# A change to a kernel

A Trainium2 kernel in raw Bass. Each change is traced through the code before it is run; then its result is given, and at the end why.

## The inputs

From the reference program:

~~~python
kernel_name = 'mk_xattn_ffn_d1_seqx_r4_ab06d1'
~~~

The reference program's inputs, by name, type and shape:

~~~text
x: float32 [4, 1024, 256]
ctx_1024: float32 [4, 64, 256]
mask_Bx1xSxS2_ik1: int32 [4, 1, 1024, 64]
L0_xattn_Wq: float32 [256, 256]
L0_xattn_bq: float32 [256]
L0_xattn_Wk: float32 [256, 16]
L0_xattn_bk: float32 [16]
L0_xattn_Wv: float32 [256, 16]
L0_xattn_bv: float32 [16]
L0_xattn_Wo: float32 [256, 256]
L0_xattn_bo: float32 [256]
L0_ffn_mix_kernel: float32 [3, 256]
L0_ffn_W1: float32 [9, 256, 64]
L0_ffn_b1: float32 [9, 64]
L0_ffn_W2: float32 [9, 64, 256]
L0_ffn_b2: float32 [9, 256]
L0_ffn_Wo1: float32 [256, 64]
L0_ffn_bo1: float32 [64]
L0_ffn_Wo2: float32 [64, 9]
L0_ffn_bo2: float32 [9]
L0_ffn_gamma: float32 [256]
L0_ffn_beta: float32 [256]
~~~

## The kernel

This version passes the check below. Parts that the changes do not touch are left out, as marked.

~~~python
from contextlib import ExitStack
import numpy as np
import concourse.bass as bass
from concourse import mybir
F32 = mybir.dt.float32
F32R = mybir.dt.float32r
BF16 = mybir.dt.bfloat16
I32 = mybir.dt.int32
ALU = mybir.AluOpType
ACT = mybir.ActivationFunctionType
AX = mybir.AxisListType
P = 128
B, S, D = 4, 1024, 256
SK = 64
H, DK = 16, 16
NPATH, DM = 9, 64
CH = 512
NJ = S // CH
NT = CH // P
KD = D // P
NPAIR = H // 2
NM = 5
# ... lines 23 to 33 left out
C_LO = C_IO + NPATH
# ... lines 35 to 41 left out
def constants():
# ... lines 43 to 60 left out
    c[:, C_IO:C_IO + NPATH] = np.arange(NPATH) - NPATH
    return c
def layer_program(nc, x, ctx, mask, Wq, bq, Wk, bk, Wv, bv, Wo, bo, mixk, W1, b1, W2, b2,
                  Wo1, bo1, Wo2, bo2, gamma, beta, consts, out):
    with ExitStack() as stack:
# ... lines 66 to 73 left out
        w1h, w1l = sb("w1h", [P, KD, NM * P], F32R), sb("w1l", [P, KD, NM * P], F32R)
        w2h, w2l = sb("w2h", [P, NM, D], F32R), sb("w2l", [P, NM, D], F32R)
        wo = sb("wo", [P, KD, D])
        wo2 = sb("wo2", [P, NPATH])
# ... lines 78 to 85 left out
        bo2s = sb("bo2s", [P, NPATH])
# ... lines 87 to 98 left out
        xin = sb("xin", [P, NJ, NT, D])
# ... lines 100 to 113 left out
        ctx_in = e[0:SK, 0:2, :].rearrange("p a (b d) -> p (a b) d", d=D)
# ... lines 115 to 124 left out
        hs = sb("hs", [P, NM, CH])
# ... lines 126 to 128 left out
        wq32 = h4s[:, :].rearrange("p (c n) -> p c n", c=KD)
        hs_flat = hs[:, :, :].rearrange("p m t -> p (m t)")
        w1_32 = hs_flat[:, 0:KD * NM * P].rearrange("p (c n) -> p c n", c=KD)
        w2_32 = hs_flat[:, KD * NM * P:KD * NM * P + NM * D].rearrange("p (m n) -> p m n", m=NM)
# ... lines 133 to 135 left out
        oh = sb("oh", [P, NT, DM], BF16)
# ... lines 137 to 148 left out
        s_ctx, s_wk, s_wq = sem("context_loaded"), sem("key_value_weights_loaded"), sem("wq_loaded")
        s_bq = sem("bq_loaded")
        s_wo_in, s_wf = sem("wo_loaded"), sem("ffn_weights_loaded")
        s_x = [sem(f"x_loaded{j}") for j in range(NJ)]
# ... lines 153 to 155 left out
        s_wqh, s_wql, s_w1h, s_w1l = sem("wq_hi"), sem("wq_lo"), sem("w1_hi"), sem("w1_lo")
        s_w2h, s_w2l, s_ones = sem("w2_hi"), sem("w2_lo"), sem("b2_selector_ones")
# ... lines 158 to 162 left out
        s_ln2v, s_ln2r, s_ln2b, s_ln2 = sem("ln2_var"), sem("ln2_rstd"), sem("ln2_bias"), sem("ln2_done")
# ... lines 164 to 171 left out
        s_nmh, s_nm = sem("negmax_hi"), sem("negmax_split")
# ... lines 173 to 191 left out
        def at(b, per_row, n):
            return b * per_row + n
        xr = x.rearrange("b (j k p) d -> p b j k d", p=P, k=NT)
# ... lines 195 to 215 left out
        class Usual(Path):
# ... lines 217 to 224 left out
            def h(self, m, rows=slice(0, P)):
                return hs[rows, m, :]
            def selected(self, m, r):
                return hs[0:r, m, :] if m < 4 else h4s[0:r, :]
# ... lines 229 to 237 left out
        class Last(Path):
            uses = ["h4", "h0", "h1", "gate", "h2", "h3", "rep0", "rep1", "rep2", "rep3", "rep4", "w2a", "w2b"]
            banks = {"h4": 4, "h0": 0, "h1": 1, "h2": 2, "h3": 3, "gate": 5, "rep0": 0, "rep1": 1, "rep2": 2, "rep3": 3,
                     "rep4": 4, "w2a": 5, "w2b": 0}
            first = 0
            tanh = 1
            def count(self, b, j, per, n):
                return n
            def bank(self, j, use):
                return self.banks[use]
            def h(self, m, rows=slice(0, P)):
                return e[rows, m, :]
            def selected(self, m, r):
                return e[0:r, m, :] if m < 4 else e[0:r, 5, :]
            def hi(self, m, r):
                return lhh[0:r, m, :] if m < 4 else xTh[0:r, 0, :]
            def lo(self, m, r):
                return qr[0:r, m, :] if m < KD else lhl[0:r, m - KD, :] if m < 4 else xTl[0:r, 0, :]
            def x(self, k):
                return xh2[:, 1, k, :]
        usual, last = Usual(s_f, s_fa, s_fv, s_hh, s_hl), Last(s_lf, s_lfa, s_lfv, s_lhh, s_lhl)
        behind = BehindSteps(s_f, s_fa, s_fv, s_hh, s_hl)
        last_y = xin[:, 1]
        def rows_of(m):
            return P if m < 4 else DM + NPATH
        block = stack.enter_context(nc.Block())
        @block.sync
# ... lines 265 to 272 stand in the diff
                sp.wait_ge(s_ln1, at(b, NJ, j + 1))
                if (b, j) == (0, 0):
                    sp.wait_ge(s_ln1d, 1)
                sp.wait_ge(s_xb, at(b, NJ, j + 1))
                sp.dma_start(xin[:, j], xr[:, b + 1, j]).then_inc(s_x[j], 16)
                sp.wait_ge(s_mb, at(b, NJ, j + 1))
                sp.dma_start(min_[:, j], mr[:, b + 1, j]).then_inc(s_m[j], 16)
            def store(b, j):
                sp.wait_ge(s_yo, 1 + at(b, NJ, j + 1))
                sp.dma_start(outr[:, b, j], y[:, :, :]).then_inc(s_out[j], 16)
            def load_ffn_weights():
                for c in range(KD):
                    load(w1_32[:, c, 0:NPATH * DM].rearrange("p (n m) -> p n m", n=NPATH),
                         W1[:, c * P:(c + 1) * P, :].rearrange("n p m -> p n m"), s_wf)
                load(w1_32[:, :, NPATH * DM:], Wo1.rearrange("(c p) m -> p c m", p=P), s_wf)
                load(w2_32[:, 0:4, :], W2[0:8].rearrange("(t a) m d -> (a m) t d", a=2), s_wf)
                load(w2_32[0:DM, 4, :], W2[8], s_wf)
                load(w2_32[DM:DM + NPATH, 4, :], b2, s_wf)
                load(wo2[DM:, :], Wo2, s_wf)
                load(b1s[:, 0:4], b1[0:8].rearrange("(t a) m -> (a m) t", a=2), s_wf)
                load(b1s[0:DM, 4:5], b1[8].rearrange("(m o) -> m o", o=1), s_wf)
                load(b1s[DM:, 4:5], bo1.rearrange("(m o) -> m o", o=1), s_wf)
                load(bo2s[:, :], row_broadcast(bo2, NPATH), s_wf)
                load(mks[:, :, :], mixk.rearrange("t (c p) -> p t c", p=P), s_wf)
                load(gms[:, :], row_broadcast(gamma, D), s_wf)
                load(bts[:, :], row_broadcast(beta, D), s_wf)
            load(xin[:, 1], xr[:, 0, 1], s_x[1])
            load(min_[:, 1], mr[:, 0, 1], s_m[1])
            load(cst[:, C_E:], consts[:, C_E:C_CST], s_cst)
            load(bc32, consts[:, C_BC:].rearrange("p (c n) -> p c n", c=KD), s_bc32)
            load(bos[:, :], row_broadcast(bo, D), s_wo_in)
            load(wo[:, :, :], Wo.rearrange("(c p) n -> p c n", p=P), s_wo_in)
# ... lines 305 to 322 left out
        def _(pe):
# ... lines 324 to 331 left out
            def context_transposed():
                pe.wait_ge(s_ident, 16)
                pe.wait_ge(s_ctx, 16)
                for b in range(B):
                    for k in range(KD):
                        i = (k * B + b) * SK
                        mm = nc.tensor.transpose(ps[:, 3, i:i + SK], ctx_in[:, b, k * P:(k + 1) * P], ident[0:SK, 0:SK])
# ... lines 339 to 380 left out
            def wq(b, j, bank, first_f=False):
                pe.wait_ge(s_xTl, at(b, NJ, j + 1))
                if first_f:
                    pe.wait_ge(s_x1, at(b, 2 * NJ, 2 * j - 2))
                elif bank == 0:
                    pe.wait_ge(s_x2T, at(b, NJ * KD, (j - 1) * KD))
                for m in range(KD):
                    ms = slice(m * P, (m + 1) * P)
                    two_pass(ps[:, bank + m, :], (lambda k: wqh[:, k, ms], lambda k: wql[:, k, ms]), lambda k: xTh[:, k, :])
                    third_pass(ps[:, bank + m, :], lambda k: wqh[:, k, ms], lambda k: xTl[:, k, :]).then_inc(s_qp, 1)
# ... lines 391 to 414 left out
            def negmax_transposed(b, j, bank, n):
                pe.wait_ge(s_nm, at(b, NJ, j + 1))
# ... lines 417 to 421 left out
            def scores_transposed(b, j, t, front):
                if t == 0:
                    if front:
                        pe.wait_ge(s_mT, at(b, NJ, j + 2))
                    else:
                        pe.wait_ge(s_nT, at(b, NJ, j + 1))
                    pe.wait_ge(s_q, at(b, NJ * KD, (j + 1) * KD))
                    pe.wait_ge(s_km, at(b, 3, 2))
                    pe.wait_ge(s_mx, at(b, NJ * NT, (j + 1) * NT))
                for g in range(4):
                    if t and g % 2 == 0:
                        pe.wait_ge(s_e, at(b, NJ * 4, j * 4 + g // 2 + 1))
                    nc.tensor.matmul(ps[:, 2 + g, :], kst[quarter(g), :], q[quarter(g), t, :], start=True, stop=False)
                for g in (0, 2, 1, 3):
                    r = half_rows(g // 2)
                    nc.tensor.matmul(ps[:, 2 + g, :], mask_ident[r, 0:P], mT[r, j, :], start=False, stop=False)
                if t == 0:
                    pe.wait_ge(s_nT, at(b, NJ, j + 1))
                for g in range(4):
                    nc.tensor.matmul(ps[:, 2 + g, :], max_rows[quarter(g), t * P:(t + 1) * P], nmT[quarter(g), :],
                                     start=False, stop=True).then_inc(s_st, 1)
# ... lines 443 to 474 left out
            def t2(b, j, bank=0):
                pe.wait_ge(s_x1, at(b, 2 * NJ, 2 * (j + 1)))
                pe.wait_ge(s_ln2, at(b, NJ, j + 1))
                for c in range(KD):
                    for k in range(NT):
                        mm = nc.tensor.transpose(ps[:, bank + c, k * P:(k + 1) * P], xh2[:, j, k, c * P:(c + 1) * P], ident)
                    mm.then_inc(s_x2p, 1)
            def take_slot(b, j, use, L):
                if L is last:
# ... lines 484 to 486 left out
                    elif use[:3] == "rep":
                        pe.wait_ge(L.s_fa, min(int(use[3]) + 2, NFA))
                    elif use == "w2a":
                        pe.wait_ge(L.s_fv, 1)
                    elif use == "w2b":
# ... lines 492 to 504 left out
            def w1(b, j, m, L=usual):
# ... lines 506 to 508 left out
                two_pass(o, (lambda k: w1h[:, k, ms], lambda k: w1l[:, k, ms]), lambda k: xmh[:, k, js])
                pe.wait_ge(s_xml, at(b, NJ * KD, (j + 1) * KD))
                third_pass(o, lambda k: w1h[:, k, ms], lambda k: xml[:, k, js]).then_inc(L.s_f, 1)
            def gate(b, j, L=usual):
                o = take_slot(b, j, "gate", L)
                pe.wait_ge(L.s_fa, L.read_by_act(b, j, L.tanh))
                for k in range(NT):
                    mm = nc.tensor.matmul(o[:, k * NPATH:(k + 1) * NPATH], thT[DM:, k * P:(k + 1) * P],
                                          wo2[DM:, :], start=True, stop=True)
                mm.then_inc(L.s_f, 1)
            def rep(b, j, m, L=usual):
# ... lines 520 to 522 left out
                for k in range(NT):
                    ks = slice(k * P, (k + 1) * P)
                    for a in range(2):
                        p = 2 * m + a
                        if p < NPATH:
                            sel = oh[:, k, p:p + 1].broadcast_to([P, DM])
                            mm = nc.tensor.matmul(o[a * DM:(a + 1) * DM, ks], sel, ident_b, start=True, stop=True)
                        else:
                            mm = nc.tensor.matmul(o[DM:, ks], oh[:, k, :], ident_b,
                                                  start=True, stop=True)
                mm.then_inc(L.s_f, 1)
            def w2_product(b, j, k, terms, L=usual):
                if k % 2 == 0 and terms == "hi":
                    take_slot(b, j, ("w2a", "w2b")[k // 2], L)
                o = ps[:, L.bank(j, ("w2a", "w2b")[k // 2]), (k % 2) * D:(k % 2 + 1) * D]
                ks = slice(k * P, (k + 1) * P)
                for m in range(NM):
                    r = rows_of(m)
                    if terms == "hi":
                        if k == 0:
                            pe.wait_ge(L.s_hh, L.count(b, j, NM, m + 1))
                        nc.tensor.matmul(o, L.hi(m, r)[:, ks], w2h[0:r, m, :], start=(m == 0), stop=False)
                        nc.tensor.matmul(o, L.hi(m, r)[:, ks], w2l[0:r, m, :], start=False, stop=False)
                    else:
                        if k == 0:
                            pe.wait_ge(L.s_hl, L.first + L.count(b, j, NM, m + 1))
                        mm = nc.tensor.matmul(o, L.lo(m, r)[:, ks], w2h[0:r, m, :], start=False, stop=(m == NM - 1))
                if k % 2 == 1 and terms == "lo":
                    mm.then_inc(L.s_f, 1)
            def w2_tiles(b, j, tiles, L=usual):
                for k in tiles:
                    w2_product(b, j, k, "hi", L)
                    w2_product(b, j, k, "lo", L)
            def step(n, front, f, after, late=None):
                banks = banks_for_max(n, f)
# ... lines 558 to 570 stand in the diff
                    wq(*front, fb)
                if not n:
                    values()
                if f:
                    w1(*f, 1)
                    gate(*f)
                if n:
                    pv(*n, front, f)
                if f:
                    rep(*f, 0)
                    w1(*f, 2)
                    w1(*f, 3)
                elif front:
                    scores_for_max(*front, 0, banks)
                    scores_for_max(*front, 1, banks)
                if not n:
                    t1(*after, 6, 1)
                if n:
                    spread(*n)
                if f:
                    rep(*f, 1)
                    if front:
                        scores_for_max(*front, 0, banks)
                    rep(*f, 2)
                    if front:
                        scores_for_max(*front, 1, banks)
# ... lines 597 to 604 stand in the diff
                    rep(*f, 3)
                    if front:
                        scores_for_max(*front, 2, banks)
                    rep(*f, 4)
                if n:
                    project_out(*n, (2, 3))
                if f and front:
                    scores_for_max(*front, 3, banks)
                if f:
                    w2_tiles(*f, (0, 1))
                    w2_tiles(*f, (2, 3))
                if front:
                    negmax_transposed(*front, 3 if f else 6 if n else 0, n)
                if after and n and not f:
                    t1(*after, 6)
                if f:
                    t2(*n)
                if after and f:
                    t1(*after, 0)
            context_transposed()
            t1(0, 0, 6)
            keys()
            pe.wait_ge(s_wqh, 1)
            pe.wait_ge(s_wql, 1)
            pe.wait_ge(s_rows, 16)
            step(None, (0, 0), None, (0, 1))
            pe.wait_ge(s_cst, 16)
# ... lines 632 to 635 left out
            for done in (s_w1h, s_w1l, s_w2h, s_w2l):
# ... lines 637 to 639 left out
                step((r, 1), (r + 1, 0), (r - 1, 1), (r + 1, 1))
            step((B - 1, 0), (B - 1, 1), (B - 2, 0), None)
            step((B - 1, 1), None, (B - 2, 1), None)
            f0, f1 = (B - 1, 0), (B - 1, 1)
            w1(*f0, 0, behind)
            w1(*f0, 4, behind)
            w1(*f0, 1, behind)
            gate(*f0, behind)
            w1(*f0, 2, behind)
            w1(*f0, 3, behind)
            rep(*f0, 0, behind)
            rep(*f0, 1, behind)
            w1(*f1, 4, last)
            rep(*f0, 2, behind)
            w1(*f1, 0, last)
            rep(*f0, 3, behind)
            w1(*f1, 1, last)
            rep(*f0, 4, behind)
            gate(*f1, last)
            w1(*f1, 2, last)
            w1(*f1, 3, last)
            for m in range(NM):
                rep(*f1, m, last)
            w2_tiles(*f0, range(NT), behind)
            w2_tiles(*f1, range(NT), last)
        @block.scalar
# ... lines 666 to 678 stand in the diff
            def split_ffn_weights():
                act.wait_ge(s_wf, 16 * WF_LOADS)
                nc.scalar.activation(w1h[:, :, :], w1_32, ACT.Copy).then_inc(s_w1h, 1)
                nc.scalar.activation(w2h[:, 0:4, :], w2_32[:, 0:4, :], ACT.Copy)
                r = DM + NPATH
                nc.scalar.activation(w2h[0:r, 4, :], w2_32[0:r, 4, :], ACT.Copy).then_inc(s_w2h, 1)
            def mask_copy(b, j, mask_bank):
                act.wait_ge(s_mTp, at(b, NJ, j + 1))
                nc.scalar.activation(mT[:, j, :], bf16_bank(mask_bank), ACT.Copy).then_inc(s_mT, 1)
            def copies_t1(b, j, bank, first=False, mask_bank=2):
                if not first:
                    act.wait_ge(s_st, at(b, NJ * NPAIR, (j - 1) * NPAIR))
                    mask_copy(b, j, mask_bank)
                act.wait_ge(s_qp, at(b, NJ * KD, j * KD))
                for c in range(KD):
                    act.wait_ge(s_xTp, at(b, NJ * KD, j * KD + c + 1))
                    nc.scalar.activation(xTh[:, c, :], ps[:, bank + c, :], ACT.Copy).then_inc(s_xTh, 1)
                if first:
                    mask_copy(b, j, mask_bank)
            def q_copy(b, j, bank):
                if (b, j) == (0, 0):
                    act.wait_ge(s_bq, 16)
                act.wait_ge(s_st, at(b, NJ * NPAIR, j * NPAIR))
                for m in range(KD):
                    act.wait_ge(s_qp, at(b, NJ * KD, j * KD + m + 1))
                    nc.scalar.activation(q[:, m, :], ps[:, bank + m, :], ACT.Identity, bias=bqs[:, m:m + 1]).then_inc(s_q, 1)
            def q_round(b, j):
                act.wait_ge(s_q, at(b, NJ * KD, (j + 1) * KD))
                nc.scalar.activation(qr[:, :, :], q[:, :, :], ACT.Copy).then_inc(s_qr, 1)
# ... lines 708 to 726 left out
            def layernorm1_apply(b, j):
                act.wait_ge(s_xTp, at(b, NJ * KD, j * KD))
                act.wait_ge(s_ln1b, at(b, NJ, j + 1))
                for k in range(NT // 2 if (b, j) == (0, 0) else NT):
                    a = nc.scalar.activation(xh1[:, k, :], xin[:, j, k, :], ACT.Identity,
# ... lines 732 to 747 left out
            def hidden(b, j, m, L=usual):
                act.wait_ge(L.s_f, L.filled(b, j, f"h{m}"))
                bank = L.bank(j, f"h{m}")
                if L is not last and m == 0:
                    act.wait_ge(s_hl, 1 + at(b, NJ * NM, j * NM))
                if m == 4:
                    if L is last:
                        act.wait_ge(s_dn, at(b, NJ, NJ))
                        act.wait_ge(s_f, usual.filled(b, 0, "gate"))
                    nc.scalar.activation(L.h(4, slice(0, DM)), ps[0:DM, bank, :], ACT.Identity, bias=b1s[0:DM, 4:5])
                    nc.scalar.activation(thT[DM:, :], ps[DM:, bank, :], ACT.Tanh, bias=b1s[DM:, 4:5]).then_inc(L.s_fa, 1)
                else:
                    nc.scalar.activation(L.h(m), ps[:, bank, :], ACT.Identity, bias=b1s[:, m:m + 1]).then_inc(L.s_fa, 1)
            def keep_xh2(b, j):
                act.wait_ge(s_yg, 1 + at(b, NJ, j))
                nc.scalar.activation(xh2f[:, :, :], xh2[:, j], ACT.Copy).then_inc(s_xh2f, 1)
            def selected_hi(b, j, m, L=usual):
                act.wait_ge(L.s_fv, L.read_by_dve(b, j, m + 2))
                r = rows_of(m)
                nc.scalar.activation(L.hi(m, r), L.selected(m, r), ACT.Copy).then_inc(L.s_hh, 1)
            def step(n, front, f, after, late=None):
                if n:
                    softmax_exp(*n, 0)
                if late and f:
                    copy_t2(*late, 6)
                    softmax_exp(*n, 1)
                    q_copy(*front, 0)
                elif late:
# ... lines 776 to 786 stand in the diff
                    if front:
                        q_copy(*front, 0 if f else 6)
                if f:
                    hidden(*f, 1)
                if f and f[1] == 0:
                    mixed_hi(f[0], 1)
                if f and n[1] == NJ - 1:
# ... lines 794 to 801 stand in the diff
                    hidden(*f, 2)
                    hidden(*f, 3)
                    keep_xh2(*f)
                    for m in range(NM):
# ... lines 806 to 811 stand in the diff
                    copies_t1(*after, 6, False, 1)
                if f:
                    layernorm2_apply(*n)
                if front:
                    maxima(*front, 3 if f else 6 if n else 0)
                if after and n and not f:
                    copies_t1(*after, 6)
                if f:
                    copy_t2(*n)
                if after and f:
                    copies_t1(*after, 0)
            act.wait_ge(s_init, 1)
            nc.scalar.activation(tables[:, :], halfneg[:, :], ACT.Exp)
            layernorm1_apply(0, 0)
            wq_high()
            copies_t1(0, 0, 6, True)
            step(None, (0, 0), None, (0, 1))
            step((0, 0), (0, 1), None, (1, 0))
            step((0, 1), (1, 0), None, (1, 1), (0, 0))
            act.wait_ge(s_w1l, 1)
            act.wait_ge(s_w2l, 1)
            act.wait_ge(s_ones, 1)
            for r in range(1, B - 1):
                step((r, 0), (r, 1), (r - 1, 0), (r + 1, 0), (0, 1) if r == 1 else None)
                step((r, 1), (r + 1, 0), (r - 1, 1), (r + 1, 1))
            step((B - 1, 0), (B - 1, 1), (B - 2, 0), None)
            step((B - 1, 1), None, (B - 2, 1), None)
# ... lines 839 to 859 left out
        def _(dve):
# ... lines 861 to 866 left out
                dve.wait_ge(s_setup_pe, 1)
                for a in range(2):
                    ins = v.tensor_copy(ctxT[:, :, :, a, :], ps[:, 3, :].rearrange("p (c b s) -> p c b s", c=KD, b=B))
                ins.then_inc(s_setup_v, 1)
            def key_weights_repeated():
                dve.wait_ge(s_wk, 16 * WK_LOADS)
                v.tensor_copy(wk8[:, :, :].rearrange("p c (h d) -> p c h d", h=8),
                              wk[:, :, :].rearrange("p c (h d) -> p c h d", h=1).broadcast_to([P, KD, 8, DK])).then_inc(s_setup_v, 1)
            def keys():
                dve.wait_ge(s_setup_pe, 2)
                v.tensor_scalar(krep[:, :, :], ps[:, 4, 0:B * SK].rearrange("p (b s) -> p b s", b=B), bks[:, 0:1],
                                float(DK) ** -0.5, ALU.add, ALU.mult).then_inc(s_setup_v, 1)
            def values():
                dve.wait_ge(s_setup_pe, 3)
                v.tensor_tensor(vall[:, :, :], ps[:, 1, 0:B * DK].rearrange("p (b d) -> p b d", b=B),
                                bvs[:, :].rearrange("p (b d) -> p b d", b=1).broadcast_to([P, B, DK]),
                                ALU.add).then_inc(s_setup_v, 1)
            def wq_lo():
                dve.wait_ge(s_wqh, 1)
                v.tensor_tensor(wql[:, :, :], wq32, wqh[:, :, :].bitcast(F32), ALU.subtract).then_inc(s_wql, 1)
            def first_layernorm1_upper():
                dve.wait_ge(s_ln1b, 1)
                for k in range(NT // 2, NT):
                    a = v.tensor_scalar(xh1[:, k, :], xin[:, 0, k, :], ln1[7][:, k:k + 1], ln1[5][:, k:k + 1], ALU.mult, ALU.add)
                a.then_inc(s_ln1d, 1)
            def layernorm2_apply(b, j):
                dve.wait_ge(s_ln2b, at(b, NJ, j + 1))
# ... lines 894 to 909 stand in the diff
                for k in range(NT):
                    a = v.scalar_tensor_tensor(out=last_y[:, k, :], in0=last.x(k), scalar=ln3[3][:, k:k + 1], in1=gms[:, :],
                                               op0=ALU.subtract, op1=ALU.mult)
                a.then_inc(s_lyg, 1)
                dve.wait_ge(s_lyg, 1)
                dve.wait_ge(s_lx1b, 1)
                dve.wait_ge(s_ln3r, c)
                for k in range(NT):
                    a = v.scalar_tensor_tensor(out=last_y[:, k, :], in0=last_y[:, k, :], scalar=ln3[7][:, k:k + 1],
                                               in1=x1[:, j, k, :], op0=ALU.mult, op1=ALU.add)
                    if k % 2 == 1:
                        a.then_inc(s_lyo, 1)
            def row_stats(src, ln, tiles):
                for k in tiles:
                    a = v.bn_stats(ln[0][:, k].rearrange("p a c -> p (a c)"), src(k))
                return a
            def variance(ln, sems, count, stats_count, sign=1.0):
                st, su, dm, mu, va, vb, ve, _ = ln
                s_stats, s_halves, s_parts, s_var = sems
                dve.wait_ge(s_stats, stats_count)
                v.tensor_tensor(su[:, :, :], st[:, :, 0, :], st[:, :, 1, :], ALU.add)
                v.tensor_tensor(dm[:, :], st[:, :, 0, 1], st[:, :, 1, 1], ALU.subtract).then_inc(s_halves, 1)
                dve.wait_ge(s_halves, count)
                v.tensor_scalar(mu[:, :], su[:, :, 1], 0.5 * sign, None, ALU.mult)
                v.tensor_scalar(va[:, :], su[:, :, 2], 1.0 / D, EPS, ALU.mult, ALU.add)
                v.scalar_tensor_tensor(out=vb[:, :], in0=dm[:, :], scalar=0.25, in1=dm[:, :],
                                       op0=ALU.mult, op1=ALU.mult).then_inc(s_parts, 1)
# ... lines 937 to 941 left out
            def normalise(dst, src, ln, s_r, s_done, count):
                dve.wait_ge(s_r, count)
                for k in range(NT):
                    a = v.tensor_scalar(dst(k), src(k), ln[3][:, k:k + 1], ln[7][:, k:k + 1], ALU.subtract, ALU.mult)
                a.then_inc(s_done, 1)
            def layernorm1_stats(b, j):
                c = at(b, NJ, j + 1)
                dve.wait_ge(s_x[j], at(b, 16, 16))
                stats(lambda k: xin[:, j, k, :], ln1, (s_ln1s, s_ln1h, s_ln1p, s_ln1v), c, -1.0)
# ... lines 951 to 954 left out
            def x_lo(b, j, bank):
                dve.wait_ge(s_qp, at(b, NJ * KD, j * KD))
                for c in range(KD):
                    dve.wait_ge(s_xTh, at(b, NJ * KD, j * KD + c + 1))
                    a = v.tensor_tensor(xTl[:, c, :], ps[:, bank + c, :], xTh[:, c, :].bitcast(F32), ALU.subtract)
                a.then_inc(s_xTl, 1)
            def q_round(b, j):
                for m in range(KD):
                    dve.wait_ge(s_q, at(b, NJ * KD, j * KD + m + 1))
                    a = v.tensor_copy(qr[:, m, :], q[:, m, :])
                a.then_inc(s_qr, 1)
# ... lines 966 to 971 left out
            def split_max(b, j):
# ... lines 973 to 976 left out
                v.tensor_tensor(nm[:, :, :, H:2 * H], maxima, nm[:, :, :, 0:H], ALU.subtract).then_inc(s_nm, 1)
# ... lines 978 to 1026 left out
            def last_column(b):
# ... lines 1028 to 1037 left out
                v.tensor_tensor(xml[:, :, col], xm[:, :, col], xmh[:, :, col].bitcast(F32), ALU.subtract).then_inc(s_xml, KD)
            def mixed_lo(b, j):
                for c in range(KD):
                    dve.wait_ge(s_xmh, at(b, NJ * KD, j * KD + c + 1))
                    js = slice(j * CH, (j + 1) * CH)
                    v.tensor_tensor(xml[:, c, js], xm[:, c, :], xmh[:, c, js].bitcast(F32), ALU.subtract).then_inc(s_xml, 1)
            def argmax(b, j, L=usual):
# ... lines 1045 to 1047 left out
                scores, found = [ps[:, bank, i * NT * NPATH:(i + 1) * NT * NPATH].rearrange("p (k n) -> p k n", n=NPATH)
                                 for i in range(2)]
                v.tensor_tensor(scores, scores, bo2s[:, :].rearrange("p (k n) -> p k n", k=1).broadcast_to([P, NT, NPATH]),
# ... lines 1051 to 1054 left out
                iota = cst[:, C_IO:C_IO + NPATH].rearrange("p (k n) -> p k n", k=1).broadcast_to([P, NT, NPATH])
                def per_tile(t):
                    return t[:, :].rearrange("p (k n) -> p k n", n=1).broadcast_to([P, NT, NPATH])
# ... lines 1058 to 1063 left out
                v.tensor_tensor(oh[:, :, 0:NPATH], iota, per_tile(gidx), ALU.is_equal).then_inc(s_oh, 1)
            def select(b, j, m, L=usual):
                dve.wait_ge(L.s_fa, L.read_by_act(b, j, min(m + 2, NFA)))
                dve.wait_ge(L.s_f, L.filled(b, j, f"rep{m}"))
                r = rows_of(m)
                v.tensor_tensor(L.selected(m, r), L.h(m, slice(0, r)), ps[0:r, L.bank(j, f"rep{m}"), :],
                                ALU.mult).then_inc(L.s_fv, 1)
            def selected_lo(b, j, m, L=usual):
                dve.wait_ge(L.s_hh, L.count(b, j, NM, m + 1))
                r = rows_of(m)
                v.tensor_tensor(L.lo(m, r), L.selected(m, r), L.hi(m, r).bitcast(F32), ALU.subtract).then_inc(L.s_hl, 1)
            def residual(b, j, half, L=usual):
                c = at(b, NJ, j + 1)
                if half == 0 and L is not last:
                    dve.wait_ge(s_xh2f, c)
                use = ("w2a", "w2b")[half]
                dve.wait_ge(L.s_f, L.filled(b, j, use))
                k = 2 * half
                x = xh2f[:, k:k + 2, :] if L is not last else xh2[:, 1, k:k + 2, :]
                v.tensor_tensor(x, x, ps[:, L.bank(j, use), :].rearrange("p (k d) -> p k d", d=D), ALU.add).then_inc(L.s_fv, 1)
            def residual_stats(b, j, half, L=usual):
                c, k = at(b, NJ, j + 1), 2 * half
                dve.wait_ge(L.s_fv, L.read_by_dve(b, j, NFV - 1 + half))
                row_stats(L.x, ln3, (k, k + 1)).then_inc(s_ln3s, 1)
                if half:
                    variance(ln3, (s_ln3s, s_ln3h, s_ln3p, s_ln3v), c, 2 * c)
            def layernorm3_apply(b, j):
                c = at(b, NJ, j + 1)
                normalise(lambda k: xh2f[:, k, :], lambda k: xh2f[:, k, :], ln3, s_ln3r, s_ln3, c)
            def step(n, front, f, after, late=None):
# ... lines 1094 to 1101 stand in the diff
                    dve.wait_ge(s_wf, 16 * WF_LOADS)
                    early_mix(late[0])
                if f and f[1] == 0:
# ... lines 1105 to 1111 stand in the diff
                if f:
                    argmax(*f)
                    select(*f, 0)
                if n:
                    invert(*n)
# ... lines 1117 to 1124 stand in the diff
                    select(*f, 1)
                    select(*f, 2)
                    if front:
                        take_max(*front, 0, banks)
                        take_max(*front, 1, banks)
                    select(*f, 3)
                    select(*f, 4)
                    if front:
                        take_max(*front, 2, banks)
                    if n:
                        x1_stats(*n, 0)
                        x1_stats(*n, 1)
                    if front:
                        take_max(*front, 3, banks)
                        split_max(*front)
                else:
                    if front:
# ... lines 1142 to 1147 stand in the diff
                if f:
                    residual(*f, 0)
                    residual_stats(*f, 0)
                    residual(*f, 1)
                if f:
                    residual_stats(*f, 1)
                if f and n[1] == NJ - 1:
                    last_column(n[0])
                if n and not front:
                    second_mix(n[0])
                if after and n:
                    x_lo(*after, 0 if f else 6)
                if f:
                    layernorm3_apply(*f)
                elif n:
                    layernorm2_apply(*n)
            layernorm1_stats(0, 0)
            transposed_context_copied()
            first_layernorm1_upper()
            memsets()
            key_weights_repeated()
            wq_lo()
            x_lo(0, 0, 6)
            keys()
            step(None, (0, 0), None, (0, 1))
            step((0, 0), (0, 1), None, (1, 0))
            step((0, 1), (1, 0), None, (1, 1), (0, 0))
# ... lines 1175 to 1180 left out
            v.memset(e[DM:, 4, :], 1.0).then_inc(s_lones, 1)
# ... lines 1182 to 1215 left out
        def _(pool):
            g = nc.gpsimd
            g.memset(halfneg[:, :], -0.5).then_inc(s_init, 1)
            g.memset(spare[:, 0:1], 0.0).then_inc(s_yg, 1)
            g.memset(spare[:, 1:2], 0.0).then_inc(s_yo, 1)
            g.memset(spare[:, 2:3], 0.0).then_inc(s_out[1], 16)
            g.memset(spare[:, 3:4], 0.0).then_inc(s_hl, 1)
            def operands(b):
                pool.wait_ge(s_st, at(b, NJ * NPAIR, 0))
                g.tensor_tensor(kmx[:, :].rearrange("p (h s) -> p h s", h=4), krep[:, bass.ds(b, 1), :].broadcast_to([P, 4, SK]),
                                cst[:, C_D4:C_D4 + 4 * SK].rearrange("p (h s) -> p h s", h=4), ALU.mult).then_inc(s_km, 1)
                g.tensor_tensor(kst[:, :].rearrange("p (h s) -> p h s", h=2), krep[:, bass.ds(b, 1), :].broadcast_to([P, 2, SK]),
                                cst[:, C_D2:C_D2 + 2 * SK].rearrange("p (h s) -> p h s", h=2), ALU.mult).then_inc(s_km, 1)
            def value_operand(b):
                pool.wait_ge(s_setup_v, 4)
                pool.wait_ge(s_cst, 16)
                pool.wait_ge(s_dn, at(b, NJ, 0))
                g.tensor_tensor(vd[:, :].rearrange("p (h d) -> p h d", h=2), vall[:, bass.ds(b, 1), :].broadcast_to([P, 2, DK]),
                                cst[:, C_VM:C_VM + 32].rearrange("p (h d) -> p h d", h=2), ALU.mult).then_inc(s_km, 1)
            def rstd(ln, s_v, s_r, c):
                pool.wait_ge(s_v, c)
                g.tensor_tensor(ln[7][:, :], ln[6][:, :], halfneg[:, :], ALU.pow).then_inc(s_r, 1)
            def rstd1(b, j):
                c = at(b, NJ, j + 1)
                rstd(ln1, s_ln1v, s_ln1r, c)
                pool.wait_ge(s_ln1r, c)
                g.tensor_tensor(ln1[5][:, :], ln1[3][:, :], ln1[7][:, :], ALU.mult).then_inc(s_ln1b, 1)
            def rstd2(b, j):
                c = at(b, NJ, j + 1)
# ... lines 1245 to 1250 stand in the diff
                pool.wait_ge(s_x[j], at(b, 16, 16))
                for k in range(NT):
                    a = g.tensor_tensor(x1[:, j, k], xin[:, j, k], bos[:, :], ALU.add)
                a.then_inc(s_xb, 1)
            def add_beta(b, j):
                pool.wait_ge(s_yo, at(b, NJ, j))
                for k in range(NT):
                    a = g.tensor_tensor(x1b[:, j, k], x1[:, j, k], bts[:, :], ALU.add)
                a.then_inc(s_x1b, 1)
            def mixed_lo(b, j):
                for c in range(KD):
                    pool.wait_ge(s_xmh, at(b, NJ * KD, j * KD + c + 1))
                    js = slice(j * CH, (j + 1) * CH)
                    g.tensor_tensor(xml[:, c, js], xm[:, c, :], xmh[:, c, js].bitcast(F32), ALU.subtract).then_inc(s_xml, 1)
            def early_mixed_lo(b):
                for c in range(KD):
                    pool.wait_ge(s_earlyh, at(b, KD, c + 1))
                    js = slice(0, CH - 1)
                    g.tensor_tensor(xml[:, c, js], xm[:, c, js], xmh[:, c, js].bitcast(F32), ALU.subtract).then_inc(s_earlyl, 1)
            def finish(b, j):
                c = at(b, NJ, j + 1)
                pool.wait_ge(s_ln3, c)
                pool.wait_ge(s_out[1 - j], at(b, 16, 16))
                for k in range(NT):
                    a = g.tensor_tensor(y[:, k], xh2f[:, k], gms[:, :], ALU.mult)
                a.then_inc(s_yg, 1)
                pool.wait_ge(s_yg, 1 + c)
                pool.wait_ge(s_x1b, c)
                for k in range(NT):
                    a = g.tensor_tensor(y[:, k], y[:, k], x1b[:, j, k], ALU.add)
                a.then_inc(s_yo, 1)
            def selected_lo(b, j, m):
                pool.wait_ge(s_hh, usual.count(b, j, NM, m + 1))
                r = rows_of(m)
                g.tensor_tensor(usual.lo(m, r), usual.selected(m, r), usual.hi(m, r).bitcast(F32), ALU.subtract).then_inc(s_hl, 1)
            def step(n, front, f, after, next_f):
                if front and front[1] == 0:
                    operands(front[0])
                if after:
                    rstd1(*after)
                if f and f[1] == 0:
                    mixed_lo(f[0], 1)
                if f and n[1] == NJ - 1:
                    early_mixed_lo(n[0])
                if front and front[1] == 0:
# ... lines 1296 to 1301 stand in the diff
                    if next_f:
                        pool.wait_ge(s_ln2, at(front[0], NJ, front[1]) - 1)
                    else:
                        pool.wait_ge(s_wo_in, 32)
                    add_bo(*front, next_f)
# ... lines 1307 to 1313 stand in the diff
                if f:
                    finish(*f)
            pool.wait_ge(s_init, 1)
            rstd1(0, 0)
            pool.wait_ge(s_setup_v, 3)
            pool.wait_ge(s_rows, 16)
            pool.wait_ge(s_bc32, 16)
            g.tensor_copy(bc[:, :, :], bc32).then_inc(s_bcr, 1)
            step(None, (0, 0), None, (0, 1), None)
            step((0, 0), (0, 1), None, (1, 0), None)
            pool.wait_ge(s_wf, 16 * WF_LOADS)
            step((0, 1), (1, 0), None, (1, 1), (0, 0))
            for r in range(1, B - 1):
                step((r, 0), (r, 1), (r - 1, 0), (r + 1, 0), (r - 1, 1))
                step((r, 1), (r + 1, 0), (r - 1, 1), (r + 1, 1), (r, 0))
            step((B - 1, 0), (B - 1, 1), (B - 2, 0), None, (B - 2, 1))
            step((B - 1, 1), None, (B - 2, 1), None, (B - 1, 0))
            f0, f1 = (B - 1, 0), (B - 1, 1)
            for k in range(NT):
                a = g.tensor_tensor(x1[:, 1, k], x1[:, 1, k], bts[:, :], ALU.add)
            a.then_inc(s_lx1b, 1)
            rstd(ln3, s_ln3v, s_ln3r, at(B - 1, NJ, 1))
            finish(*f0)
            rstd(ln3, s_ln3v, s_ln3r, at(B - 1, NJ, 2))
WK_LOADS = 4
WF_LOADS = KD + 1 + 4 + 3 + 4
_PREFIX = ("L0_xattn_", "L0_ffn_")
_ATTN = ["Wq", "bq", "Wk", "bk", "Wv", "bv", "Wo", "bo"]
# ... lines 1342 to 1355 left out
~~~

## The check

Each version is built for the chip and then run in the instruction-level simulator with its race detector on. The run must end, and the outputs must be finite and agree with the reference within bounds. A version can fail by a data race, a semaphore race, a deadlock, NaN or inf, wrong values, a read of memory that it has not written, or a refusal by the build. The simulator fills memory that was never written with NaN and refuses most reads of bytes that still belong to an earlier tile.

## Change 1, to the kernel above

~~~diff
--- before.py
+++ after.py
@@ -265,8 +265,9 @@
         def _(sp):
             def load(dst, src, s):
                 sp.dma_start(dst, src).then_inc(s, 16)
+            load(xin[:, 0], xr[:, 0, 0], s_x[0])
             load(cst[:, C_ID:C_D4], consts[:, C_ID:C_D4], s_ident)
-            load(xin[:, 0], xr[:, 0, 0], s_x[0])
+            load(ctx_in, ctx.rearrange("b s d -> s b d"), s_ctx)
             load(min_[:, 0], mr[:, 0, 0], s_m[0])
             load(cst[:, C_D4:C_E], consts[:, C_D4:C_E], s_rows)
             def next_inputs(b, j):
@@ -558,13 +559,19 @@
                 fb = 0 if f else 6
                 if n:
                     scores_transposed(*n, 0, front)
-                if late:
+                if late and f:
                     wq(*front, fb, f)
-                    t2(*late, 6 if f else 0)
+                    t2(*late, 6)
                     scores_transposed(*n, 1, front)
+                elif late:
+                    t2(*late)
+                    scores_transposed(*n, 1, front)
+                    wq(*front, fb)
                 if f:
                     w1(*f, 0)
                     w1(*f, 4)
+                if n == (0, 0):
+                    wq(*front, fb)
                 if n and not late:
                     scores_transposed(*n, 1, front)
                 if front and not late and n != (0, 0):
@@ -597,8 +604,6 @@
                 elif front:
                     scores_for_max(*front, 2, banks)
                     scores_for_max(*front, 3, banks)
-                if not n:
-                    wq(*after, fb)
                 if n:
                     project_out(*n, (0, 1))
                 if f:
@@ -666,13 +671,13 @@
         def _(act):
             def load(dst, src, s):
                 act.dma_start(dst, src).then_inc(s, 16)
-            load(ctx_in, ctx.rearrange("b s d -> s b d"), s_ctx)
-            load(wq32, Wq.rearrange("(c p) n -> p c n", p=P), s_wq)
             load(wk[:, :, :], Wk.rearrange("(c p) n -> p c n", p=P), s_wk)
             load(wv[:, :, :], Wv.rearrange("(c p) n -> p c n", p=P), s_wk)
             load(bks[:, :], bk.rearrange("(h p o) -> h p o", h=1, o=1).broadcast_to([P // DK, DK, 1]), s_wk)
             load(bvs[:, :], row_broadcast(bv, DK), s_wk)
             load(bqs[:, :], bq.rearrange("(c p) -> p c", p=P), s_bq)
+            act.wait_ge(s_x[0], 16)
+            load(wq32, Wq.rearrange("(c p) n -> p c n", p=P), s_wq)
             def wq_high():
                 act.wait_ge(s_wq, 16)
                 nc.scalar.activation(wqh[:, :, :], wq32, ACT.Copy).then_inc(s_wqh, 1)
@@ -776,11 +781,10 @@
                     copy_t2(*late)
                     softmax_exp(*n, 1)
                     q_copy(*front, 6)
+                    q_round(*front)
                 if f:
                     hidden(*f, 0)
                     hidden(*f, 4)
-                if n and n == (0, 0):
-                    split_ffn_weights()
                 if not late:
                     if n:
                         softmax_exp(*n, 1)
@@ -794,8 +798,6 @@
                     early_mixed_hi(n[0])
                 if after and f:
                     layernorm1_apply(*after)
-                if front and f:
-                    q_round(*front)
                 if n:
                     pv_copy(*n)
                 if f:
@@ -806,6 +808,8 @@
                         selected_hi(*f, m)
                 if after and not f:
                     layernorm1_apply(*after)
+                if n == (0, 0):
+                    split_ffn_weights()
                 if late and not f:
                     early_mixed_hi(n[0])
                 if not n:
@@ -894,16 +898,6 @@
                 for k in range(NT):
                     a = v.tensor_scalar(xh2[:, j, k, :], x1[:, j, k, :], ln2[7][:, k:k + 1], ln2[5][:, k:k + 1], ALU.mult, ALU.add)
                 a.then_inc(s_ln2, 1)
-            def ffn_weights_lo():
-                dve.wait_ge(s_w1h, 1)
-                v.tensor_tensor(w1l[:, :, :], w1_32, w1h[:, :, :].bitcast(F32), ALU.subtract).then_inc(s_w1l, 1)
-                dve.wait_ge(s_w2h, 1)
-                v.tensor_tensor(w2l[:, 0:4, :], w2_32[:, 0:4, :], w2h[:, 0:4, :].bitcast(F32), ALU.subtract)
-                r = DM + NPATH
-                v.tensor_tensor(w2l[0:r, 4, :], w2_32[0:r, 4, :], w2h[0:r, 4, :].bitcast(F32),
-                                ALU.subtract).then_inc(s_w2l, 1)
-                dve.wait_ge(s_w2l, 1)
-                v.memset(hs[DM:, 4, :], 1.0).then_inc(s_ones, 1)
             def last_finish(b, j):
                 c = at(b, NJ, j + 1)
                 dve.wait_ge(s_ln3v, c)
@@ -1094,8 +1088,6 @@
                 banks = banks_for_max(n, f)
                 if after:
                     layernorm1_stats(*after)
-                if n and n == (0, 0):
-                    ffn_weights_lo()
                 if late and f:
                     last_column(late[0])
                 elif late:
@@ -1105,7 +1097,7 @@
                     second_mix(f[0])
                 if f and n[1] == NJ - 1:
                     early_mix(n[0])
-                if front and not f:
+                if front and (f or not late):
                     q_round(*front)
                 if not n:
                     values()
@@ -1117,8 +1109,6 @@
                 if front and not f:
                     take_max(*front, 0, banks)
                     take_max(*front, 1, banks)
-                if not n:
-                    x_lo(*after, 6)
                 if n:
                     attn_normalise(*n)
                 if f:
@@ -1142,6 +1132,8 @@
                         take_max(*front, 2, banks)
                         take_max(*front, 3, banks)
                         split_max(*front)
+                    if not n:
+                        x_lo(*after, 6)
                     if n:
                         x1_stats(*n, 0)
                         x1_stats(*n, 1)
@@ -1245,6 +1237,18 @@
                 rstd(ln2, s_ln2v, s_ln2r, c)
                 pool.wait_ge(s_ln2r, c)
                 g.tensor_tensor(ln2[5][:, :], ln2[3][:, :], ln2[7][:, :], ALU.mult).then_inc(s_ln2b, 1)
+            def ffn_weights_lo(front):
+                pool.wait_ge(s_w1h, 1)
+                g.tensor_tensor(w1l[:, :, :], w1_32, w1h[:, :, :].bitcast(F32), ALU.subtract).then_inc(s_w1l, 1)
+                pool.wait_ge(s_w2h, 1)
+                pool.wait_ge(s_nm, at(front[0], NJ, front[1] + 1))
+                g.tensor_tensor(w2l[:, 0:4, :], w2_32[:, 0:4, :], w2h[:, 0:4, :].bitcast(F32), ALU.subtract)
+                r = DM + NPATH
+                g.tensor_tensor(w2l[0:r, 4, :], w2_32[0:r, 4, :], w2h[0:r, 4, :].bitcast(F32),
+                                ALU.subtract).then_inc(s_w2l, 1)
+                pool.wait_ge(s_w2l, 1)
+                g.memset(hs[DM:, 4, :], 1.0).then_inc(s_ones, 1)
+                pool.wait_ge(s_ones, 1)
             def add_bo(b, j, f):
                 if f:
                     pool.wait_ge(s_x1b, at(f[0], NJ, f[1] + 1))
@@ -1296,6 +1300,8 @@
                     value_operand(front[0])
                 if n and n[1] == NJ - 1 and not f:
                     early_mixed_lo(n[0])
+                    pool.wait_ge(s_nm, at(front[0], NJ, front[1] + 1))
+                    rstd2(*n)
                 if next_f:
                     add_beta(*next_f)
                 if front:
@@ -1307,7 +1313,9 @@
                 if f:
                     for m in range(NM):
                         selected_lo(*f, m)
-                if n:
+                if n == (0, 0):
+                    ffn_weights_lo(front)
+                if n and (f or n == (0, 0)):
                     rstd2(*n)
                 if f:
                     rstd(ln3, s_ln3v, s_ln3r, at(f[0], NJ, f[1] + 1))
~~~

### Trace

1. Hunks in order.
 - SP: `xin[:, 0]` is loaded first, and `ctx_in` (s_ctx) moves from the ACT queue to the SP queue.
 - PE step: the `late` case splits on `f`. Without `f`: t2 in bank 0, scores_transposed 1, then wq in banks 6-7. For `n == (0, 0)` a wq(front) is added, and `wq(*after, fb)` in the first step is removed.
 - ACT loads: Wq goes last, behind `act.wait_ge(s_x[0], 16)`.
 - ACT step: q_round is added in the late, no-f branch and removed from the f steps. split_ffn_weights moves later.
 - DVE: ffn_weights_lo is removed, the q_round condition changes, and x_lo(after) moves behind split_max.
 - Pool: ffn_weights_lo is added (w1l, w2l, hs, s_w1l, s_w2l, s_ones). rstd2 for (0,1) moves earlier.

2. Loads. Can the new wait on s_x[0] be met by a wrong increment? The next load on it, `sp.dma_start(xin[:, j], ...)`, waits s_ln1 >= 1. The ACT half of layernorm1_apply(0,0) comes after this wait in the ACT stream, so the value 16 is only the first DMA. SP waits for nothing before that load, so ACT is released. s_ctx still receives 16 once. WK_LOADS = 4 still matches wk, wv, bks, bvs. wq32 lies in h4s, whose printed writers come only in the f steps.

3. wq call count. First step: `wq(*front, fb)` in its unchanged place for (0,0), with the trailing wq(0,1) gone. Step n=(0,0): the added call makes wq(0,1), and the old call excludes `n != (0, 0)`. Step n=(0,1), late without f: the new elif makes wq(1,0). Step n=(1,0), late with f: the first branch. The others use the `not late` call. Each tile is multiplied once, so s_qp keeps its count.

4. Does wq(0,1) in banks 6-7 meet a reader? t1(0,1) fills 6-7. ACT copies xTh, and x_lo waits s_xTh for both c before its read. wq waits s_xTl >= 2. All readers are finished before the overwrite. The first step's negmax uses bank 0 and scores_transposed uses banks 2-5, so neither touches 6-7.

5. x_lo later on DVE, in the first step. split_max(0,0) needs scores of (0,0), which PE issues without wq(0,1) now. PE then runs negmax(0,0), scores_transposed(0,0,0), and the wait for s_xTl. DVE's x_lo needs ACT's copies, which precede `maxima` in ACT, and s_qp >= 2 from PE's wq(0,0), which those copies wait for too. The waits form no circle.

6. Step n=(0,0), q chain: ACT does softmax_exp 0 and 1, then q_copy(0,1), waiting s_st >= 8 and s_qp >= 4. PE issues scores_transposed 0, wq, then scores_transposed 1 (four s_st each, 8 in all). s_e for t=1 comes from softmax_exp 0. All are reachable.

7. Late step, PE: t2(0,0) waits s_x1 >= 2 and s_ln2 >= 1. The wq wait for s_xTl used to precede t2; does its removal free a bank early? DVE runs x_lo(1,0) before layernorm2_apply(0,0), so s_ln2 >= 1 is later on the DVE stream than that x_lo. wq(1,0) still waits s_xTl >= 3 before banks 6-7. ACT order is softmax_exp 0, copy_t2, softmax_exp 1, q_copy, q_round, which matches PE's.

8. q_round producers. DVE: (0,0), (0,1), then every step with both front and f. ACT: (1,0) only. Seven fronts after the first, no double and no gap: DVE's `(f or not late)` excludes exactly late without f. Overwriting qr: q_copy(1,0) waits s_st >= 16, and those PE matmuls are behind scores_for_max(0,1) in PE's in-order stream. q_round waits s_q after that. The increments of s_qr by the two engines are chained: DVE's for (0,1) before ACT's for (1,0) through s_st, which PE raises behind scores_for_max(0,1), and ACT's for (1,0) before DVE's next through s_q.

9. DVE q_round in f steps now sits before argmax; does ACT need anything that DVE does later? ACT reaches q_copy after hidden(f,0) and hidden(f,4), or after copy_t2 in the late case. hidden needs w1(f,0) and w1(f,4), whose s_xml comes from last_column (before q_round on DVE) or from Pool. mixed_hi needs second_mix, also before. The selects come only after. take_slot's ordinary waits are left out. No cycle shows.

10. Pool ffn_weights_lo, after add_bo(0,1). It waits s_w1h and s_w2h from ACT's split, now behind layernorm1_apply(1,0), whose s_ln1b comes from rstd1 earlier on Pool. The split waits s_wf, fed by SP. It then waits s_nm >= 2, which is DVE's split_max(0,1) and needs no later Pool work. rstd2(0,0) follows, then DVE's layernorm2_apply, then t2 in the next step. Long, but acyclic.

11. Operands: GpSimd reads and writes SBUF only, so its lack of PSUM access is not in play. Subtract into F32R with a bitcast input is the form Pool's mixed_lo already has, with dtypes legal there. Partitions 0:73 and 64:128 are ordinary.

12. The memset of `hs[DM:, 4, :]` covers flat 2048..2559, which is w2_32 rows m=3 and m=4. The first w2l subtract reads m=3 there and has no increment; only the second increments s_w2l. The Trainium skill warns that consecutive Pool instructions are no barrier between cores. Here every core reads and overwrites its own 16 partitions, each finishing its share in order, and the memset waits s_w2l. No other core's partitions are read. ACT's reads for w2h are behind s_w2h on a FIFO engine.

13. Removed from DVE: its own order between the ones and `select`. ACT waits s_w1l, s_w2l and s_ones before its loop over r, and select waits s_fa from hidden. That orders Pool's memset before DVE's read and before ACT's overwrite of hs. PE waits `for done in (s_w1h, s_w1l, s_w2h, s_w2l)`.

14. rstd2 count: (0,0) at the end of its step, (0,1) in the new place, all others with f. Once each. In the new place Pool waits s_earlyh (ACT, after layernorm1_apply(1,1), whose rstd1 is already issued), s_nm >= 3, and s_ln2v >= 2. DVE's stats of (0,1) need x1 from the previous add_bo and project_out; add_bo(1,0), now behind, is not needed. add_bo(1,0) still waits s_ln2 >= 1 before overwriting x1[:, 0], and add_beta(0,0) still precedes it.

15. Weighing: no fault is found. The riskiest access is Pool's memset over the staged w2_32, closed by `pool.wait_ge(s_w2l, 1)` and by ACT's wait on s_ones. What remains is a cycle through left-out lines, chiefly take_slot and SP's tail. The forecast is that it passes.

Verdict before the run: it passes the check (chance of passing: 83 in 100).

### Result

The version passed the check. It also gave the right result on a Trainium2 chip.

## Why change 1 passed

A near version failed with a data race:

~~~text
RaceCondition: Serialization hazard (Pool instruction with Q7 core 0 writing SBUF partitions 64-79 then Pool instruction with Q7 core 4 writing SBUF partitions 64-79): the earlier instruction is Pool instruction #32 and engine Pool is only synchronized with Pool instructions through #31 when the current instruction issues; two Q7 cores both reading, or both writing, the same 16 SBUF partitions at the same time can corrupt data and hang the Pool engine (seen on trn2 hardware). Make the Pool engine wait for the earlier instruction's completion before it issues the current one.
Earlier instruction:
[cut]
~~~

From that version to this one:

~~~diff
--- before.py
+++ after.py
@@ -1249,4 +1249,5 @@
                 pool.wait_ge(s_w2l, 1)
                 g.memset(hs[DM:, 4, :], 1.0).then_inc(s_ones, 1)
+                pool.wait_ge(s_ones, 1)
             def add_bo(b, j, f):
                 if f:
~~~

The riskiest place is the move of `ffn_weights_lo` from DVE to Pool, above all its last write, `g.memset(hs[DM:, 4, :], 1.0)`. DM is 64, so this operand starts at partition 64 and Q7 core 0 serves partitions 64-79.

The Pool work that follows in the `(0, 0)` step is `rstd2(*n)`. Its first `tensor_tensor` writes `ln2[7][:, :]` from partition 0, so core 4 writes 64-79. Its wait on `s_ln2v` comes from DVE statistics and does not show the memset complete.

The rule comes from the message: two Q7 cores both reading, or both writing, the same 16 partitions at once can corrupt data and hang Pool. The Trainium skill's GPSIMD page agrees that consecutive Pool instructions do not order the cores.

The near version lacked only the added `pool.wait_ge(s_ones, 1)`. Its message names core 0, then core 4, on 64-79; the pair is likely this memset and that `tensor_tensor`. The wait holds Pool until the memset completes.

On the other side, `pool.wait_ge(s_w2l, 1)` finishes the subtracts, which start at partition 0, before the memset. In the earlier kernel the memset ran on DVE, so no Q7 core took part. This version also gave the right result on a chip.

The trace in hindsight. The right outcome was reached without the deciding line: no step tests `pool.wait_ge(s_ones, 1)`.

Step 12 is false in "every core reads and overwrites its own 16 partitions". The memset starts at 64, so core 0 takes 64-79, which core 4 served in the subtracts starting at 0. The `s_w2l` wait it quotes does close that side; the side after the memset was not examined.

Step 11 is false in "Partitions 0:73 and 64:128 are ordinary": the start at 64 shifts the core map.

Step 15 repeats the gap by closing the memset with `s_w2l` and ACT's wait, neither of which holds the next Pool instruction.

The other counts hold. The pass settles the doubt in steps 9 and 15 about cycles through left-out lines such as `take_slot`.

To carry over. When a write whose operand starts above partition 0 moves to Pool, map its Q7 cores from that start and check that Pool waits for completion both before it and before the next Pool instruction on those partitions.
